# A change to a kernel

A Trainium2 kernel in raw Bass. Each change is traced through the code before it is run; then its result is given, and at the end why.

## The inputs

From the reference program:

~~~python
kernel_name = 'mk_audio_tower_d1_tok_audfeat1024_r4_a05583'
~~~

The reference program's inputs, by name, type and shape:

~~~text
x: float32 [64, 125, 128]
L0_tok_W: float32 [256, 256]
L0_tok_b: float32 [256]
L0_tok_gamma: float32 [256]
L0_tok_beta: float32 [256]
L0_attn_Wq: float32 [256, 256]
L0_attn_Wk: float32 [256, 256]
L0_attn_Wv: float32 [256, 256]
L0_attn_Wo: float32 [256, 256]
L0_ffn_router_w: float32 [256, 4]
L0_ffn_router_b: float32 [4]
L0_ffn_w1: float32 [4, 256, 1024]
L0_ffn_w3: float32 [4, 256, 1024]
L0_ffn_w2: float32 [4, 1024, 256]
~~~

## The kernel

This version passes the check below. Parts that the changes do not touch are left out, as marked.

~~~python
from contextlib import ExitStack
import concourse.bass as bass
from concourse import mybir
F32 = mybir.dt.float32
F32R = mybir.dt.float32r
I32 = mybir.dt.int32
U32 = mybir.dt.uint32
ALU = mybir.AluOpType
ACT = mybir.ActivationFunctionType
AX = mybir.AxisListType
CLIPS, SEQ, HEADS, HD = 64, 64, 16, 16
DM = HEADS * HD
TOKENS = CLIPS * SEQ
TILE = 128
PAIRS = TOKENS // (2 * TILE)
EXPERTS, FF = 4, 1024
KC = DM // 128
R = 32
# ... lines 19 to 33 left out
def constants():
# ... lines 35 to 43 left out
    clip = (p[:, None] // 64 == np.arange(2)).astype(np.float32)
# ... lines 45 to 55 left out
    put("eps_ln", 1e-5)
# ... lines 57 to 59 left out
def wait(eng, sem, value):
    if not isinstance(value, int) or value > 0:
        eng.wait_ge(sem, value)
def wait_apart(eng, passed, sem, value):
# ... lines 64 to 77 stand in the diff
            return ctx.enter_context(nc.sbuf_tensor(name, shape, dt))
        self.chosen = sb("chosen", [128, BLOCKS, EXPERTS])
        self.table = sb("table", [1, 2 * BLOCKS], I32)
        self.xg = sb("xg", [128, 4, ROW])
        self.wa = sb("wa", [128, FCH, 2, KC, 128])
# ... lines 83 to 98 left out
def attention_phase(nc, patches, w_tok, vecs, w_qkv, w_o, w_r, consts, w13, w2, out, rows, shared):
    with ExitStack() as ctx:
        def sb(name, shape, dt=F32):
            return ctx.enter_context(nc.sbuf_tensor(name, shape, dt))
        def sem(name):
            return ctx.enter_context(nc.semaphore(name))
# ... lines 105 to 113 left out
        vec = sb("vec", [128, 3, DM])
        rbias = sb("rbias", [128, EXPERTS])
        def k(name):
            return K[:, C[name][0]:C[name][1]]
        pt = sb("pt", [128, 2, KC, 128])
        y = sb("y", [128, 2, DM])
        yg = sb("yg", [128, 2, DM])
        st1 = sb("st1", [128, 2, 6])
        mv1 = sb("mv1", [128, 2, 2])
        sd1 = sb("sd1", [128, 2])
        rs1 = sb("rs1", [128, 2])
        st2 = sb("st2", [128, 2, 6])
        mv2 = sb("mv2", [128, 2, 2])
# ... lines 127 to 133 stand in the diff
        sq = sb("sq", [128, 2, 2 * DM])
        nrm = sb("nrm", [128, 2, 2, HEADS])
        aug = sb("aug", [128, 2, 2, HEADS, 2, R])
        xb = sb("xb", [128, 2, 2, 2, 2, HEADS])
        yb = sb("yb", [128, 2, 2, 2, 2, HEADS])
# ... lines 139 to 152 left out
        ath = sb("ath", [128, 2, 2, 2, 64], F32R)
        atl = sb("atl", [128, 2, 2, 2, 64], F32R)
        x2 = sb("x2", [128, 2, DM])
        st3 = sb("st3", [128, 2, 6])
        mv3 = sb("mv3", [128, 2, 2])
        sd3 = sb("sd3", [128, 2])
# ... lines 159 to 195 left out
        be = sb("be", [128, BLOCKS])
# ... lines 197 to 202 left out
        chosen = shared.chosen
        PS = ctx.enter_context(nc.psum_tensor("PS", [128, 8, 512], F32))
        M0, M1, M2, M3, P0, D0, D1, P1 = (PS[:, n, :] for n in range(8))
        DB, PB = (D0, D1), (P0, P1)
        def at_bank(u):
            return M1[:, u * 256:(u + 1) * 256].rearrange("p (c g q) -> p c g q", c=2, g=2)
        names = """const_in pt_in e_done y_ready st1_ready mv1_ready sd1_ready rs1_ready yn_ready yg_ready h_ready held_in
            st2_ready mv2_ready sd2_ready rs2_ready hn_ready ht_done hnT_ready hnTl_ready qk_done v_done sq_ready data_ready
            v_ready nrm_ready nq_ready aug_ready tk_done tka_ready tkb_ready tq_done tq_ready xy_done xs_hi xs_ready yh_ready yl_ready ybd_ready
            d_done p_done dist_ready den_ready dsum_ready ra_ready rb_ready c_ready ln_ready e_ready w_ready
            av_done rden_ready an_ready at_done at_ready atl_ready wo_done x2_ready st3_ready mv3_ready sd3_ready rs3_ready
            xn_ready xnt_done xnT_ready lg_done lg_ready gt_ready ge_ready rk_ready headready lm_ready ex_ready
            px_done px_ready gate_step gate_ready tok_step slot_step slot_ready out_stored
            zero_ready padzero_ready init_ready tab_step pad_ready padrow_ready tab_ready pad_out embed_in passed_pe passed_dve passed_pool""".split()
        S = {n: sem(n) for n in names}
# ... lines 218 to 220 left out
        def _(sp):
            for dst, src, ready in ((K[:, :], consts, "embed_in"), (wtok[:, :, :], w_tok, "embed_in"),
# ... lines 223 to 225 left out
                if ready == "const_in" and src is w_qkv:
                    sp.dma_start(pt[:, :, :, :], patches[0]).then_inc(S["pt_in"], 16)
                sp.dma_start(dst, src).then_inc(S[ready], 16)
            def write_padding():
                sp.wait_ge(S["pad_ready"], 1)
                sp.wait_ge(S["padrow_ready"], 1)
                for e in range(EXPERTS):
                    end = sp.value_load(padrow[0:1, e:e + 1], min_val=e * REGION, max_val=e * REGION + TOKENS - 2 * TILE)
                    for at, tiles in ((0, 4), (BLOCK, 2)):
                        sp.dma_start(rows[bass.ds(end + at, tiles * 128), :].rearrange("(s p) n -> p s n", p=128),
# ... lines 236 to 254 stand in the diff
            for c in range(EARLY):
                shared.load_wa(sp, w13, e, c)
            sp.wait_ge(S["out_stored"], 16 * PAIRS)
        @block.tensor
        def _(pe):
            pe.wait_ge(S["embed_in"], 16 * 3)
            def distances(a, u):
                if u == 1:
                    wait(pe, S["dist_ready"], 4 * a + 2)
                for j in range(8):
                    mm = pe.matmul(DB[j // 4][:, (j % 4) * 128:(j % 4 + 1) * 128], tk[:, u, j, :],
                                   tq[:, u, j, :, :].rearrange("p g q -> p (g q)"), start=True, stop=True)
                mm.then_inc(S["d_done"], 1)
            def densities(a, u, g):
                if u == 1:
                    wait(pe, S["den_ready"], 4 * a + 2 - g)
                wait(pe, S["ybd_ready"], 4 * a + 4 - 2 * g)
                own = slice(g * 8, g * 8 + 8)
                pe.matmul(PB[g][:, :], xs[:, u, :], ybdh[:, own, :].rearrange("p h q -> p (h q)"), start=True, stop=False)
                pe.matmul(PB[g][:, :], xs[:, u, :], ybdl[:, own, :].rearrange("p h q -> p (h q)"), start=False, stop=True)\
                  .then_inc(S["p_done"], 1)
            def project(f, u):
                for bank, n0, n1, done in ((2 * u, 0, 2 * DM, "qk_done"), (2 * u + 1, 2 * DM, 3 * DM, "v_done")):
                    for t, (x, w) in enumerate(((hnTh, wqkvh), (hnTh, wqkvl), (hnTl, wqkvh))):
                        if t == 2 and u == 0 and bank == 0:
                            wait(pe, S["hnTl_ready"], f + 1)
                        for c in range(KC):
# ... lines 282 to 297 stand in the diff
                if back:
                    wait(pe, S["v_ready"], 4 * i)
                    for u in range(2):
                        wait(pe, S["w_ready"], 2 * b + u + 1)
                        if u == 1:
                            wait(pe, S["xs_ready"], i + 1 if att else PAIRS)
                            wait(pe, S["yl_ready"], i + 1 if att else PAIRS)
                        for j in range(8):
                            bank = PS[:, 1 + 2 * u + j // 4, (j % 4) * 4 * VW:(j % 4 + 1) * 4 * VW]
                            mm = pe.matmul(bank, prob[:, u, j * 128:(j + 1) * 128],
                                           v[1 - par][:, u, j, :, :, :].rearrange("p a b c -> p (a b c)"),
                                           start=True, stop=True)
                        mm.then_inc(S["av_done"], 1)
                if att:
                    wait(pe, S["tq_ready"], 4 * a + 4)
# ... lines 313 to 319 stand in the diff
                    for u in range(2):
                        for c in range(2):
                            mm = pe.transpose(M1[:, (2 * u + c) * 128:(2 * u + c + 1) * 128],
                                              an[:, u, c, :, :].rearrange("p a b -> p (a b)"), k("ident"))
                    mm.then_inc(S["at_done"], 1)
                if att:
                    densities(a, 0, 0)
                if back:
                    wait(pe, S["at_ready"], 2 * i)
                    wait(pe, S["atl_ready"], 2 * i)
                    for u in range(2):
                        for t, (x, w) in enumerate(((ath, woh), (ath, wol), (atl, woh))):
                            for g in range(2):
# ... lines 333 to 358 stand in the diff
                        wait(pe, S["den_ready"], 4 * a + 4)
                    for u in range(2):
                        for c in range(KC):
                            mm = pe.transpose(P1[:, (2 * u + c) * 128:(2 * u + c + 1) * 128],
# ... lines 363 to 368 stand in the diff
                    for u in range(2):
                        for c in range(KC):
                            mm = pe.matmul(P1[:, u * 4:u * 4 + 4], xnT[:, u, c, :], wr[:, c, :],
                                           start=(c == 0), stop=(c == KC - 1))
                    mm.then_inc(S["lg_done"], 1)
                if front:
                    for u in range(2):
                        wait(pe, S["aug_ready"], 6 * (2 * f + u + 1))
                        wait(pe, S["data_ready"], 2 * (2 * f + u + 1))
                        wait(pe, S["sq_ready"], 2 * f + u + 1)
                        wait(pe, S["v_ready"], 4 * f + 2 * u + 2)
                        for m in range(8):
                            mm = pe.transpose(PS[:, 2 * u + m // 4, (m % 4) * 128:(m % 4 + 1) * 128],
                                              aug[:, u, 1, 2 * m:2 * m + 2, :, :].rearrange("p a b c -> p (a b c)"),
                                              k("ident"))
                        mm.then_inc(S["tk_done"], 1)
                        if att:
                            wait(pe, S["dist_ready"], 4 * a + 3 + u)
                        for m in range(8):
                            mm = pe.matmul(DB[u][:, m * 64:(m + 1) * 64],
                                           aug[:, u, 0, 2 * m:2 * m + 2, :, :].rearrange("p a b c -> p (a b c)"),
                                           k("fold"), start=True, stop=True)
                        mm.then_inc(S["tq_done"], 1)
                    wait_apart(pe, S["passed_pe"], S["den_ready"], 4 * a + 4 if att else 0)
# ... lines 393 to 395 left out
                    for u in range(2):
                        mm = pe.matmul(P0[:, 256:320], yb[:, u, :, :, :, :].rearrange("p s a b c -> p (s a b c)"),
                                       k("fold"), start=(u == 0), stop=(u == 1))
                    mm.then_inc(S["xy_done"], 1)
                if back:
# ... lines 401 to 404 left out
                    pe.matmul(P1[:, 24:32], k("ones"), msk, start=True, stop=True).then_inc(S["px_done"], 1)
            walk(pe, step)
        @block.vector
        def _(dve):
            dve.memset(aug[:, :, :, :, :, :], 0.0).then_inc(S["zero_ready"], 1)
# ... lines 410 to 415 left out
            for c in range(2):
                for u in range(2):
                    own = slice(64 * c, 64 * c + 64)
# ... lines 419 to 426 left out
            def stats(src, st, mv, p, n1, n2, ready, upto):
                dve.wait_ge(ready, upto)
                for u in range(2):
                    last = dve.bn_stats(st[:, u, :], src(u)).then_inc(S[n1], 1)
                wait_apart(dve, S["passed_dve"], S[n1], 2 * p + 2)
                for u in range(2):
                    last = dve.bn_aggr(mv[:, u, :], st[:, u, :]).then_inc(S[n2], 1)
            def inverse(sd, rs, p, n1, n2):
                dve.wait_ge(S[n1], p + 1)
                dve.reciprocal(rs[:, :], sd[:, :]).then_inc(S[n2], 1)
                dve.wait_ge(S[n2], p + 1)
            def densities(a, u):
                for half in (1, 0):
                    dve.wait_ge(S["p_done"], 4 * a + 2 * u + 2 - half)
                    if u == 0 and half == 1:
                        wait(dve, S["w_ready"], 2 * a)
                    dve.tensor_scalar(den[:, u, half * 512:(half + 1) * 512], PB[half][:, :], 1e-6, None,
                                      ALU.max).then_inc(S["den_ready"], 1)
            def add_density(a, u):
                dve.wait_ge(S["dist_ready"], 4 * a + 2 * u + 2)
                dve.wait_ge(S["den_ready"], 4 * a + 2 * u + 2)
                dve.tensor_tensor(dsum[:, u, :], dist[:, u, :], den[:, u, :], ALU.add).then_inc(S["dsum_ready"], 1)
            def probabilities(a, u):
# ... lines 450 to 452 left out
                dve.tensor_tensor(prob[:, u, :], dist[:, u, :], den[:, u, :], ALU.mult).then_inc(S["w_ready"], 1)
            def normalise(b, u):
                dve.wait_ge(S["av_done"], 2 * b + u + 1)
                for g in range(2):
                    own = slice(64 * g, 64 * g + 64)
                    den_ps = PS[own, 1 + 2 * u:3 + 2 * u, 0:16 * VW].rearrange(
                        "p k (j c d e) -> p k j c d e", j=4, c=2, d=2)[:, :, :, :, g, HD]
                    dve.reciprocal(rden[own, u, :, :, :], den_ps).then_inc(S["rden_ready"], 1)
                if u == 0:
                    wait(dve, S["at_done"], b)
                for g in range(2):
                    own = slice(64 * g, 64 * g + 64)
                    dve.wait_ge(S["rden_ready"], 4 * b + 2 * u + g + 1)
                    for q in range(2):
                        o_ps = PS[own, 1 + 2 * u + q, 0:16 * VW].rearrange(
                            "p (j c d e) -> p j c d e", j=4, c=2, d=2)[:, :, :, g, 0:HD]
# ... lines 469 to 474 stand in the diff
                dve.tensor_tensor(mg[:, :, :], ex[:, :, :], mask[par][:, :, :], ALU.mult).then_inc(S["gate_step"], 1)
                dve.wait_ge(S["gate_step"], g0 + 1)
                dve.tensor_reduce(s2[:, :], mg[:, :, :], AX.X, ALU.add).then_inc(S["gate_step"], 1)
# ... lines 478 to 480 left out
                dve.tensor_tensor(xrow[par][:, :, DM:DM + 4], mg[:, :, :],
                                  r2[:, :].unsqueeze(2).to_broadcast([128, 2, 4]), ALU.mult).then_inc(S["gate_step"], 1)
                dve.tensor_copy(xrow[par][:, :, DM + 4:DM + 5], tokno[:, :].unsqueeze(2)).then_inc(S["gate_step"], 1)
# ... lines 484 to 498 stand in the diff
                    dve.tensor_copy(wqkvh[:, :, :], wqkv[:, :, :]).then_inc(S["init_ready"], 1)
                    dve.tensor_copy(woh[:, :, :], wo[:, :, :]).then_inc(S["init_ready"], 1)
                    dve.wait_ge(S["init_ready"], 8)
                    dve.tensor_tensor(wqkvl[:, :, :], wqkv[:, :, :], wqkvh[:, :, :].bitcast(F32), ALU.subtract)\
# ... lines 503 to 514 stand in the diff
                if back:
                    for u in range(2):
                        dve.wait_ge(S["at_ready"], 2 * b + 2)
# ... lines 518 to 549 stand in the diff
                    wait(dve, S["scat_lo"], 32 * (i - 2))
                    for u in range(2):
                        dve.tensor_scalar(xrow[1 - par][:, u, 0:DM], x2[:, u, :], mv3[:, u, 0:1], rs3[:, u:u + 1],
                                          ALU.subtract, ALU.mult).then_inc(S["xn_ready"], 1)
# ... lines 554 to 589 stand in the diff
                                      rbias[:, :].unsqueeze(1).to_broadcast([128, 2, 4]), ALU.add).then_inc(S["lg_ready"], 1)
                    dve.wait_ge(S["lg_ready"], i)
                    g0 = 4 * b
                    for u in range(2):
                        other = lg[:, u, :].unsqueeze(1).to_broadcast([128, 4, 4])
                        this = lg[:, u, :].unsqueeze(2).to_broadcast([128, 4, 4])
                        dve.tensor_tensor(gt[:, u, :, :], other, this, ALU.is_gt).then_inc(S["gt_ready"], 1)
                        dve.tensor_tensor(ge[:, u, :, :], other, this, ALU.is_ge).then_inc(S["ge_ready"], 1)
                    dve.tensor_reduce(m1[:, :, 0], lg[:, :, :], AX.X, ALU.max).then_inc(S["rk_ready"], 1)
                    dve.wait_ge(S["gt_ready"], 4 * b + 2)
                    dve.wait_ge(S["ge_ready"], 4 * b + 2)
                    dve.tensor_tensor(gt[:, :, :, :].rearrange("p u i j -> p u (i j)"),
                                      gt[:, :, :, :].rearrange("p u i j -> p u (i j)"),
                                      k("after").unsqueeze(1).to_broadcast([128, 2, 16]), ALU.mult).then_inc(S["gt_ready"], 1)
                    dve.tensor_tensor(ge[:, :, :, :].rearrange("p u i j -> p u (i j)"),
                                      ge[:, :, :, :].rearrange("p u i j -> p u (i j)"),
                                      k("before").unsqueeze(1).to_broadcast([128, 2, 16]), ALU.mult).then_inc(S["ge_ready"], 1)
                    dve.wait_ge(S["gt_ready"], 4 * b + 3)
                    dve.wait_ge(S["ge_ready"], 4 * b + 3)
                    dve.tensor_tensor(gt[:, :, :, :], gt[:, :, :, :], ge[:, :, :, :], ALU.add).then_inc(S["gt_ready"], 1)
                    dve.wait_ge(S["rk_ready"], 2 * b + 1)
                    wait(dve, S["ex_ready"], b)
                    dve.tensor_tensor(lm[:, :, :], lg[:, :, :], m1[:, :, :].to_broadcast([128, 2, 4]), ALU.subtract)\
                       .then_inc(S["lm_ready"], 1)
                    dve.wait_ge(S["gt_ready"], 4 * b + 4)
                    dve.tensor_reduce(rk[:, :, :].rearrange("p u e -> p (u e)"),
                                      gt[:, :, :, :].rearrange("p u i j -> p (u i) j"), AX.X, ALU.add)\
                       .then_inc(S["rk_ready"], 1)
                    dve.wait_ge(S["rk_ready"], 2 * b + 2)
                    wait(dve, S["slot_ready"], 2 * (i - 2))
# ... lines 620 to 625 stand in the diff
                    dve.wait_ge(S["tk_done"], 2 * f + 1)
                    if att:
                        dve.wait_ge(S["d_done"], 2 * a + 2)
                    dve.tensor_copy(tk[:, 0, 4:8, :], M1[:, :].rearrange("p (m n) -> p m n", m=4))\
                       .then_inc(S["tkb_ready"], 1)
                if front:
                    dve.wait_ge(S["tk_done"], 2 * f + 2)
                    dve.tensor_copy(tk[:, 1, 4:8, :], M3[:, :].rearrange("p (m n) -> p m n", m=4))\
                       .then_inc(S["tkb_ready"], 1)
                    dve.wait_ge(S["xy_done"], f + 1)
# ... lines 636 to 646 left out
                    dve.tensor_tensor(yl[:, :], yT, yh[:, :].bitcast(F32), ALU.subtract).then_inc(S["yl_ready"], 1)
# ... lines 648 to 655 left out
            dve.wait_ge(S["slot_step"], 14 * (PAIRS - 1) + 4)
# ... lines 657 to 685 left out
        def _(act):
            act.wait_ge(S["embed_in"], 16 * 3)
            act.wait_ge(S["zero_ready"], 5)
            def deviation(mv, sd, p, eps, n1, n2, used):
                act.wait_ge(S[n1], 2 * p + 2)
                wait(act, S[used], p)
                act.activation(sd[:, :], mv[:, :, 1], ACT.Sqrt, bias=k(eps)).then_inc(S[n2], 1)
            def distances(a, u):
                act.wait_ge(S["d_done"], 2 * a + u + 1)
                for half in range(2):
                    if half == 0:
                        wait(act, S["w_ready"], 2 * a)
                    act.activation(dist[:, u, half * 512:(half + 1) * 512], DB[half][:, :], ACT.Relu)\
                       .then_inc(S["dist_ready"], 1)
            def roots(a, u):
                act.wait_ge(S["dsum_ready"], 2 * a + u + 1)
                act.activation(dist[:, u, :], dist[:, u, :], ACT.Sqrt).then_inc(S["ra_ready"], 1)
                act.activation(dsum[:, u, :], dsum[:, u, :], ACT.Sqrt).then_inc(S["rb_ready"], 1)
            def split(f, u):
                act.wait_ge(S["qk_done"], 2 * f + u + 1)
                wait(act, S["nrm_ready"], 2 * f + u - 1 if u else 2 * f)
                act.activation(sq[:, u, :], PS[:, 2 * u, :], ACT.Square).then_inc(S["sq_ready"], 1)
                if u == 0:
                    wait(act, S["tq_done"], 2 * f)
                for c in range(2):
                    own = slice(64 * c, 64 * c + 64)
                    act.activation(aug[own, u, :, :, c, 0:HD],
                                   PS[own, 2 * u, :].rearrange("p (a h e) -> p a h e", a=2, h=HEADS), ACT.Copy)\
                       .then_inc(S["data_ready"], 1)
# ... lines 715 to 719 left out
            def factors(f, a, u, att):
                act.wait_ge(S["tk_done"], 2 * f + u + 1)
                if att and u == 0:
                    act.wait_ge(S["d_done"], 2 * a + 2)
                act.activation(tk[:, u, 0:4, :].rearrange("p a b -> p (a b)"), PS[:, 2 * u, :], ACT.Copy)\
                   .then_inc(S["tka_ready"], 1)
                act.wait_ge(S["tq_done"], 2 * f + u + 1)
                for g in range(2):
# ... lines 728 to 758 stand in the diff
                    act.activation(xnT[:, :, :, :].rearrange("p a b c -> p (a b c)"), P1[:, :], ACT.Copy)\
# ... lines 760 to 765 stand in the diff
                if att:
                    weights(a, 0)
                if front:
                    factors(f, a, 0, att)
                if att:
                    weights(a, 1)
                if back:
# ... lines 773 to 777 left out
                if back:
                    act.wait_ge(S["px_done"], i)
                    wait(act, S["slot_ready"], 2 * b)
                    act.activation(px[:, :, :, :].rearrange("p a b c -> p (a b c)"), P1[:, 16:32], ACT.Copy)\
                       .then_inc(S["px_ready"], 1)
            walk(act, step)
        @block.gpsimd
        def _(pool):
            pool.wait_ge(S["embed_in"], 16 * 3)
            pool.memset(pad[:, :, :], 0.0).then_inc(S["padzero_ready"], 1)
            for s in range(2):
# ... lines 789 to 796 stand in the diff
                    pool.wait_ge(S["px_ready"], c + 1)
                    pool.wait_ge(S["headready"], c + 1)
                    def link(n, ins):
                        ins.then_inc(S["slot_step"], 1)
                        pool.wait_ge(S["slot_step"], s0 + n)
                    link(1, pool.tensor_tensor(slot[:, 0, :], px[:, 0, 0, :], base[:, :], ALU.add))
                    link(2, pool.tensor_tensor(mid[:, :], px[:, 1, 0, :], base[:, :], ALU.add))
                    link(3, pool.tensor_tensor(slot[:, 1, :], px[:, 0, 1, :], mid[:, :], ALU.add))
# ... lines 805 to 813 left out
                    link(10, pool.tensor_tensor(hi[:, :, :], t3[:, :, 0:1], t3[:, :, 1:2], ALU.add))
                    link(11, pool.tensor_tensor(hi[:, :, :], hi[:, :, :], t3[:, :, 2:3], ALU.add))
                    link(12, pool.tensor_tensor(t2[:, :, :], slot[:, :, 0:2], slot[:, :, 2:4], ALU.add))
                    link(13, pool.tensor_tensor(tot[:, :, :], t2[:, :, 0:1], t2[:, :, 1:2], ALU.add))
                    link(14, pool.tensor_tensor(lo[:, :, :], tot[:, :, :], hi[:, :, :], ALU.subtract))
                    wait(pool, S["scat_hi"], 32 * c)
                    wait_apart(pool, S["passed_pool"], S["scat_lo"], 32 * c)
# ... lines 821 to 835 stand in the diff
                        pool.wait_ge(S["pad_out"], 16 * (2 * EXPERTS + 1))
                    wait_apart(pool, S["passed_pool"], S["gate_step"], 5 * c + 5)
                    for u in range(2):
                        for ix, done in ((ihi, "scat_hi"), (ilo, "scat_lo")):
                            pool.indirect_dma_start(rows[:, :], bass.IndirectOffsetOnAxis(ap=ix[:, u, :], axis=0),
                                                    xrow[par][:, u, :], None).then_inc(S[done], 16)
                if att:
# ... lines 843 to 847 left out
                if front:
                    for g in (1, 0):
                        own = slice(g * 8, g * 8 + 8)
                        head = K[:, C["head"][0] + g * 8:C["head"][0] + g * 8 + 8].unsqueeze(2).to_broadcast([128, 8, 64])
                        for part, dst, ready in ((yh, ybdh, "yh_ready"), (yl, ybdl, "yl_ready")):
# ... lines 853 to 855 left out
                            pool.tensor_tensor(dst[:, own, :], part[:, :].bitcast(F32).unsqueeze(1).to_broadcast([128, 8, 64]),
                                               head, ALU.mult).then_inc(S["ybd_ready"], 1)
            walk(pool, step)
def mixture_phase(nc, rows, w13, w2, consts, out, shared):
    with ExitStack() as ctx:
        def sb(name, shape, dt=F32):
            return ctx.enter_context(nc.sbuf_tensor(name, shape, dt))
        def sem(name):
            return ctx.enter_context(nc.semaphore(name))
        ident = sb("identb", [128, 128])
# ... lines 866 to 882 left out
        PS = ctx.enter_context(nc.psum_tensor("PB", [128, 8, 512], F32))
        names = """ident_in gsel_ready gsum_ready gate_ready tok_ready t_done xh_ready xl_ready wah_ready wal_ready wbh_ready
            wbl_ready h1_done h3_done act1_ready hid_ready hh_ready hl_ready o_done oy_act oy_dve added passed_pool""".split()
        S = {n: sem(n) for n in names}
# ... lines 887 to 944 left out
        def _(pe):
            pe.wait_ge(S["ident_in"], 16)
            def transpose_x(i):
# ... lines 948 to 950 left out
                for c in range(KC):
                    for r in range(4):
                        mm = pe.transpose(PS[:, T + c, r * 128:(r + 1) * 128], xg[:, r, c * 128:(c + 1) * 128],
                                          ident[:, :])
                mm.then_inc(S["t_done"], 1)
            def hidden(i, par, c):
# ... lines 957 to 961 left out
                for w, (bank, used, done) in enumerate(((H1, "act1_ready", "h1_done"), (H3, "hid_ready", "h3_done"))):
                    wait(pe, S[used], n - 1)
                    for m in range(KC):
                        for t, (a, b) in enumerate(((wah, xh[par]), (wah, xl[par]), (wal, xh[par]))):
                            mm = pe.matmul(PS[:, bank + c % 2, :], a[:, c, w, m, :], b[:, m, :],
                                           start=(m == 0 and t == 0), stop=(m == KC - 1 and t == 2))
                    mm.then_inc(S[done], 1)
            def output(i, c):
# ... lines 970 to 977 left out
                for r in range(4):
                    for t, (a, b) in enumerate(((hh, wbh), (hh, wbl), (hl, wbh))):
                        mm = pe.matmul(PS[:, O + r // 2, (r % 2) * DM:(r % 2 + 1) * DM],
# ... lines 981 to 1171 left out
~~~

## The check

Each version is built for the chip and then run in the instruction-level simulator with its race detector on. The run must end, and the outputs must be finite and agree with the reference within bounds. A version can fail by a data race, a semaphore race, a deadlock, NaN or inf, wrong values, a read of memory that it has not written, or a refusal by the build. The simulator fills memory that was never written with NaN and refuses most reads of bytes that still belong to an earlier tile. The race detector takes semaphore waits and drains, with what follows from them, as order. Queue order serves between TensorE's matmuls and transposes, except in the row-tile case below; on another engine it does not order a compute instruction's write after an earlier compute instruction's read, whatever the distance. It also counts as data races, when nothing orders them, two engines on one PSUM bank and 32-partition quadrant, reads included; two matmuls from different row tiles of one tiling mode into one bank and quadrant; and two Pool instructions in which different Q7 cores both read or both write the same 16 partitions, the cores being counted from each operand's start partition. A wait on an engine's compute instruction covers its earlier compute instructions. Most reads of SBUF or PSUM bytes last written under another tensor's name are refused, padding included.

## Change 1, to the kernel above

~~~diff
--- before.py
+++ after.py
@@ -64,14 +64,16 @@
     wait(eng, sem, value)
     eng.sem_inc(passed, 1)
 def walk(eng, step):
+    def stages(i):
+        return (0 <= i + 2 < PAIRS, 0 <= i + 1 < PAIRS, 0 <= i < PAIRS, 0 <= i - 1 < PAIRS, 0 <= i - 2)
     first, last = 4, PAIRS - 3
-    for i in range(-1, first):
-        step(i, i % 2, i + 1 < PAIRS, 0 <= i, 1 <= i, 2 <= i)
+    for i in range(-2, first):
+        step(i, i % 2, *stages(i))
     with eng.Fori(0, (last - first + 1) // 2) as n:
         for s in range(2):
-            step(2 * n + first + s, (first + s) % 2, True, True, True, True)
+            step(2 * n + first + s, (first + s) % 2, True, True, True, True, True)
     for i in range(last + 1, PAIRS + 2):
-        step(i, i % 2, i + 1 < PAIRS, i < PAIRS, i < PAIRS + 1, True)
+        step(i, i % 2, *stages(i))
 class Shared:
     def __init__(self, nc, ctx):
         def sb(name, shape, dt=F32):
@@ -127,7 +129,7 @@
         sd2 = sb("sd2", [128, 2])
         rs2 = sb("rs2", [128, 2])
         h = [sb(f"h{s}", [128, 2, DM]) for s in range(2)]
-        held = sb("held", [128, 2, DM])
+        held = [sb(f"held{s}", [128, 2, DM]) for s in range(2)]
         hn = sb("hn", [128, 2, DM])
         hnTh = sb("hnTh", [128, 2, KC, 128], F32R)
         hnTl = sb("hnTl", [128, 2, KC, 128], F32R)
@@ -236,19 +238,20 @@
                                      pad[:, 0:tiles, :]).then_inc(S["pad_out"], 16)
                 sp.dma_start(rows[EXPERTS * REGION:EXPERTS * REGION + BLOCK, :].rearrange("(s p) n -> p s n", p=128),
                              pad[:, :, :]).then_inc(S["pad_out"], 16)
-            def step(i, par, front, att, back, route):
+            def step(i, par, embed, front, att, back, route):
                 if isinstance(i, int) and i == PAIRS:
                     write_padding()
-                if front and not (isinstance(i, int) and i < 0):
-                    wait(sp, S["e_done"], i + 1)
-                    sp.dma_start(pt[:, :, :, :], patches[i + 1]).then_inc(S["pt_in"], 16)
+                if embed and not (isinstance(i, int) and i < -1):
+                    wait(sp, S["e_done"], i + 2)
+                    sp.dma_start(pt[:, :, :, :], patches[i + 2]).then_inc(S["pt_in"], 16)
+                if att:
+                    wait(sp, S["h_ready"], i + 1)
+                    wait(sp, S["x2_ready"], i - 1)
+                    sp.dma_start(held[par][:, :, :], h[par][:, :, :]).then_inc(S["held_in"], 16)
                 if back:
                     wait(sp, S["x2_ready"], i)
                     sp.dma_start(out[bass.ds((i - 1) * 256, 256), :].rearrange("(u p) n -> p u n", p=128),
                                  x2[:, :, :]).then_inc(S["out_stored"], 16)
-                if att:
-                    wait(sp, S["h_ready"], i + 1)
-                    sp.dma_start(held[:, :, :], h[par][:, :, :]).then_inc(S["held_in"], 16)
             walk(sp, step)
             sp.wait_ge(S["tab_ready"], 1)
             e = shared.expert(sp, 0)
@@ -282,16 +285,26 @@
                             mm = pe.matmul(PS[:, bank, 0:n1 - n0], x[:, u, c, :], w[:, c, n0:n1],
                                            start=(t == 0 and c == 0), stop=(t == 2 and c == KC - 1))
                     mm.then_inc(S[done], 1)
-            def step(i, par, front, att, back, route):
-                f, a, b = i + 1, i, i - 1
-                if front:
-                    wait(pe, S["pt_in"], 16 * (f + 1))
+            def step(i, par, embed, front, att, back, route):
+                g, f, a, b = i + 2, i + 1, i, i - 1
+                if embed:
+                    wait(pe, S["pt_in"], 16 * (g + 1))
+                    wait(pe, S["y_ready"], g)
                     wait(pe, S["tka_ready"], 2 * f - 1)
                     for u in range(2):
                         for c in range(KC):
                             mm = pe.matmul(M0[:, u * DM:(u + 1) * DM], pt[:, u, c, :], wtok[:, c, :],
                                            start=(c == 0), stop=(c == KC - 1))
                     mm.then_inc(S["e_done"], 1)
+                if front:
+                    wait(pe, S["hn_ready"], 2 * f + 2)
+                    wait(pe, S["px_ready"], i - 1)
+                    wait(pe, S["den_ready"], 4 * i)
+                    for u in range(2):
+                        for c in range(KC):
+                            mm = pe.transpose(P1[:, (2 * u + c) * 128:(2 * u + c + 1) * 128],
+                                              hn[:, u, c * 128:(c + 1) * 128], k("ident"))
+                    mm.then_inc(S["ht_done"], 1)
                 if att or back:
                     wait(pe, S["tka_ready"], 2 * (i + 1) if att else 2 * PAIRS)
                     wait(pe, S["tkb_ready"], 2 * (i + 1) if att else 2 * PAIRS)
@@ -313,7 +326,10 @@
                     distances(a, 0)
                     wait(pe, S["xs_ready"], a + 1)
                     wait(pe, S["yl_ready"], a + 1)
-                    wait(pe, S["px_ready"], i - 1)
+                    if front:
+                        wait(pe, S["hnTl_ready"], f + 1)
+                    else:
+                        wait(pe, S["px_ready"], i - 1)
                     densities(a, 0, 1)
                 if back:
                     wait(pe, S["an_ready"], 8 * i)
@@ -333,26 +349,18 @@
                                 mm = pe.matmul(M2[:, u * DM:(u + 1) * DM], x[:, u, g, :, :].rearrange("p c q -> p (c q)"),
                                                w[:, g, :], start=(t == 0 and g == 0), stop=(t == 2 and g == 1))
                     mm.then_inc(S["wo_done"], 1)
-                if att:
-                    distances(a, 1)
-                if front:
-                    wait(pe, S["hn_ready"], 2 * f + 2)
-                    for u in range(2):
-                        for c in range(KC):
-                            mm = pe.transpose(M3[:, (2 * u + c) * 128:(2 * u + c + 1) * 128],
-                                              hn[:, u, c * 128:(c + 1) * 128], k("ident"))
-                    mm.then_inc(S["ht_done"], 1)
-                if att:
-                    densities(a, 1, 1)
-                    densities(a, 1, 0)
                 if front:
                     wait(pe, S["hnT_ready"], f + 1)
                     if isinstance(i, int) and i < 0:
                         pe.wait_ge(S["const_in"], 16 * 4)
                         pe.wait_ge(S["init_ready"], 10)
-                    if back:
-                        wait(pe, S["x2_ready"], i)
+                    if embed:
+                        wait(pe, S["y_ready"], g + 1)
                     project(f, 0)
+                if att:
+                    distances(a, 1)
+                    densities(a, 1, 1)
+                    densities(a, 1, 0)
                 if back:
                     wait(pe, S["xn_ready"], 2 * i)
                     if att:
@@ -363,6 +371,8 @@
                                               xrow[1 - par][:, u, c * 128:(c + 1) * 128], k("ident"))
                     mm.then_inc(S["xnt_done"], 1)
                 if front:
+                    if back:
+                        wait(pe, S["x2_ready"], i)
                     project(f, 1)
                 if back:
                     wait(pe, S["xnT_ready"], i)
@@ -469,6 +479,35 @@
                         dst = an[own, u, :, 4 * q:4 * q + 4, :].rearrange("p c j e -> p j c e")
                         dve.tensor_tensor(dst, o_ps, rden[own, u, q, :, :].unsqueeze(3).to_broadcast([64, 4, 2, HD]),
                                           ALU.mult).then_inc(S["an_ready"], 1)
+            def project_out(f, u, par):
+                dve.wait_ge(S["v_done"], 2 * f + u + 1)
+                for c in range(2):
+                    own = slice(64 * c, 64 * c + 64)
+                    dve.tensor_copy(v[1 - par][own, u, :, c, :, 0:HD],
+                                    PS[own, 2 * u + 1, 0:DM].rearrange("p (j g e) -> p j g e", j=8, g=2))\
+                       .then_inc(S["v_ready"], 1)
+                dve.wait_ge(S["sq_ready"], 2 * f + u + 1)
+                if u == 0:
+                    wait(dve, S["xy_done"], f)
+                dve.tensor_reduce(nrm[:, u, :, :].rearrange("p a b -> p (a b)"),
+                                  sq[:, u, :].rearrange("p (a e) -> p a e", e=HD), AX.X, ALU.add)\
+                   .then_inc(S["nrm_ready"], 1)
+                dve.wait_ge(S["nrm_ready"], 2 * f + u + 1)
+                dve.tensor_scalar(nrm[:, u, 0, :], nrm[:, u, 0, :], 0.25, None, ALU.mult).then_inc(S["nq_ready"], 1)
+                dve.wait_ge(S["nq_ready"], 2 * f + u + 1)
+                nq = nrm[:, u, 0, :].unsqueeze(2).to_broadcast([128, HEADS, 2])
+                nk = nrm[:, u, 1, :].unsqueeze(2).to_broadcast([128, HEADS, 2])
+                clip = k("clip").unsqueeze(1).to_broadcast([128, HEADS, 2])
+                neg = k("negclip").unsqueeze(1).to_broadcast([128, HEADS, 2])
+                dve.tensor_tensor(aug[:, u, 0, :, :, HD], nq, clip, ALU.mult).then_inc(S["aug_ready"], 1)
+                dve.tensor_tensor(aug[:, u, 1, :, :, HD + 1], nk, clip, ALU.mult).then_inc(S["aug_ready"], 1)
+                for copy in range(2):
+                    dve.scalar_tensor_tensor(out=xb[:, u, copy, u, :, :].rearrange("p c h -> p h c"), in0=nk,
+                                             scalar=1.0, in1=neg, op0=ALU.subtract, op1=ALU.mult)\
+                       .then_inc(S["aug_ready"], 1)
+                    dve.scalar_tensor_tensor(out=yb[:, u, copy, u, :, :].rearrange("p c h -> p h c"), in0=nq,
+                                             scalar=1.0, in1=neg, op0=ALU.subtract, op1=ALU.mult)\
+                       .then_inc(S["aug_ready"], 1)
             def gates(c, par):
                 g0 = 5 * c
                 dve.wait_ge(S["ex_ready"], c + 1)
@@ -484,15 +523,15 @@
                 dve.wait_ge(S["gate_step"], g0 + 5)
                 dve.tensor_scalar(tokno[:, :], tokno[:, :], 256.0, None, ALU.add).then_inc(S["tok_step"], 1)
                 dve.wait_ge(S["tok_step"], c + 1)
-            def step(i, par, front, att, back, route):
-                f, a, b = i + 1, i, i - 1
-                if front:
-                    dve.wait_ge(S["e_done"], f + 1)
-                    wait(dve, S["yn_ready"], 2 * f)
+            def step(i, par, embed, front, att, back, route):
+                g, f, a, b = i + 2, i + 1, i, i - 1
+                if embed:
+                    dve.wait_ge(S["e_done"], g + 1)
+                    wait(dve, S["yg_ready"], g)
                     dve.tensor_tensor(y[:, :, :], M0[:, :].rearrange("p (u n) -> p u n", u=2),
                                       vec[:, 0:1, :].to_broadcast([128, 2, DM]), ALU.add).then_inc(S["y_ready"], 1)
-                    stats(lambda u: y[:, u, :], st1, mv1, f, "st1_ready", "mv1_ready", S["y_ready"], f + 1)
-                if isinstance(i, int) and i < 0:
+                    stats(lambda u: y[:, u, :], st1, mv1, g, "st1_ready", "mv1_ready", S["y_ready"], g + 1)
+                if isinstance(i, int) and i < -1:
                     dve.wait_ge(S["const_in"], 16 * 4)
                     dve.tensor_scalar(wqkv[:, :, 0:DM], wqkv[:, :, 0:DM], -2.0, None, ALU.mult).then_inc(S["init_ready"], 1)
                     dve.wait_ge(S["init_ready"], 6)
@@ -503,12 +542,16 @@
                        .then_inc(S["init_ready"], 1)
                     dve.tensor_tensor(wol[:, :, :], wo[:, :, :], woh[:, :, :].bitcast(F32), ALU.subtract)\
                        .then_inc(S["init_ready"], 1)
+                if front:
+                    dve.wait_ge(S["hnT_ready"], f + 1)
+                    dve.tensor_tensor(hnTl[:, :, :, :].rearrange("p a b c -> p (a b c)"), P1[:, :],
+                                      hnTh[:, :, :, :].rearrange("p a b c -> p (a b c)").bitcast(F32), ALU.subtract)\
+                       .then_inc(S["hnTl_ready"], 1)
                 if back:
                     normalise(b, 0)
                     normalise(b, 1)
-                if front:
-                    inverse(sd1, rs1, f, "sd1_ready", "rs1_ready")
-                    wait(dve, S["yg_ready"], f)
+                if embed:
+                    inverse(sd1, rs1, g, "sd1_ready", "rs1_ready")
                     for u in range(2):
                         dve.tensor_scalar(y[:, u, :], y[:, u, :], mv1[:, u, 0:1], rs1[:, u:u + 1], ALU.subtract,
                                           ALU.mult).then_inc(S["yn_ready"], 1)
@@ -518,32 +561,20 @@
                         dve.tensor_tensor(atl[:, u, :, :, :].rearrange("p g c q -> p c g q"), at_bank(u),
                                           ath[:, u, :, :, :].bitcast(F32).rearrange("p g c q -> p c g q"), ALU.subtract)\
                            .then_inc(S["atl_ready"], 1)
+                if att:
+                    densities(a, 0)
+                    add_density(a, 0)
                 if route:
                     gates(i - 2, par)
-                if front:
-                    stats(lambda u: h[1 - par][:, u, :], st2, mv2, f, "st2_ready", "mv2_ready", S["h_ready"], f + 1)
-                if att:
-                    densities(a, 0)
-                if front:
-                    inverse(sd2, rs2, f, "sd2_ready", "rs2_ready")
-                    wait(dve, S["ht_done"], f)
-                    for u in range(2):
-                        dve.tensor_scalar(hn[:, u, :], h[1 - par][:, u, :], mv2[:, u, 0:1], rs2[:, u:u + 1],
-                                          ALU.subtract, ALU.mult).then_inc(S["hn_ready"], 1)
                 if back:
                     dve.wait_ge(S["wo_done"], i)
                     wait(dve, S["out_stored"], 16 * (i - 1))
                     dve.wait_ge(S["held_in"], 16 * i)
-                    dve.tensor_tensor(x2[:, :, :], M2[:, :].rearrange("p (u n) -> p u n", u=2), held[:, :, :],
+                    dve.tensor_tensor(x2[:, :, :], M2[:, :].rearrange("p (u n) -> p u n", u=2), held[1 - par][:, :, :],
                                       ALU.add).then_inc(S["x2_ready"], 1)
                     stats(lambda u: x2[:, u, :], st3, mv3, b, "st3_ready", "mv3_ready", S["x2_ready"], i)
                 if front:
-                    dve.wait_ge(S["hnT_ready"], f + 1)
-                    dve.tensor_tensor(hnTl[:, :, :, :].rearrange("p a b c -> p (a b c)"), M3[:, :],
-                                      hnTh[:, :, :, :].rearrange("p a b c -> p (a b c)").bitcast(F32), ALU.subtract)\
-                       .then_inc(S["hnTl_ready"], 1)
-                if att:
-                    add_density(a, 0)
+                    project_out(f, 0, par)
                 if back:
                     inverse(sd3, rs3, b, "sd3_ready", "rs3_ready")
                     wait(dve, S["scat_hi"], 32 * (i - 2))
@@ -554,36 +585,10 @@
                 if att:
                     densities(a, 1)
                     add_density(a, 1)
-                if front:
-                    for u in range(2):
-                        dve.wait_ge(S["v_done"], 2 * f + u + 1)
-                        for c in range(2):
-                            own = slice(64 * c, 64 * c + 64)
-                            dve.tensor_copy(v[1 - par][own, u, :, c, :, 0:HD],
-                                            PS[own, 2 * u + 1, 0:DM].rearrange("p (j g e) -> p j g e", j=8, g=2))\
-                               .then_inc(S["v_ready"], 1)
-                        dve.wait_ge(S["sq_ready"], 2 * f + u + 1)
-                        if u == 0:
-                            wait(dve, S["xy_done"], f)
-                        dve.tensor_reduce(nrm[:, u, :, :].rearrange("p a b -> p (a b)"),
-                                          sq[:, u, :].rearrange("p (a e) -> p a e", e=HD), AX.X, ALU.add)\
-                           .then_inc(S["nrm_ready"], 1)
-                        dve.wait_ge(S["nrm_ready"], 2 * f + u + 1)
-                        dve.tensor_scalar(nrm[:, u, 0, :], nrm[:, u, 0, :], 0.25, None, ALU.mult).then_inc(S["nq_ready"], 1)
-                        dve.wait_ge(S["nq_ready"], 2 * f + u + 1)
-                        nq = nrm[:, u, 0, :].unsqueeze(2).to_broadcast([128, HEADS, 2])
-                        nk = nrm[:, u, 1, :].unsqueeze(2).to_broadcast([128, HEADS, 2])
-                        clip = k("clip").unsqueeze(1).to_broadcast([128, HEADS, 2])
-                        neg = k("negclip").unsqueeze(1).to_broadcast([128, HEADS, 2])
-                        dve.tensor_tensor(aug[:, u, 0, :, :, HD], nq, clip, ALU.mult).then_inc(S["aug_ready"], 1)
-                        dve.tensor_tensor(aug[:, u, 1, :, :, HD + 1], nk, clip, ALU.mult).then_inc(S["aug_ready"], 1)
-                        for copy in range(2):
-                            dve.scalar_tensor_tensor(out=xb[:, u, copy, u, :, :].rearrange("p c h -> p h c"), in0=nk,
-                                                     scalar=1.0, in1=neg, op0=ALU.subtract, op1=ALU.mult)\
-                               .then_inc(S["aug_ready"], 1)
-                            dve.scalar_tensor_tensor(out=yb[:, u, copy, u, :, :].rearrange("p c h -> p h c"), in0=nq,
-                                                     scalar=1.0, in1=neg, op0=ALU.subtract, op1=ALU.mult)\
-                               .then_inc(S["aug_ready"], 1)
+                if embed:
+                    stats(lambda u: h[par][:, u, :], st2, mv2, g, "st2_ready", "mv2_ready", S["h_ready"], g + 1)
+                if front:
+                    project_out(f, 1, par)
                 if back:
                     dve.wait_ge(S["lg_done"], i)
                     dve.tensor_tensor(lg[:, :, :], P1[:, 0:8].rearrange("p (u e) -> p u e", u=2),
@@ -620,6 +625,12 @@
                     dve.tensor_scalar(mask[1 - par][:, :, :], rk[:, :, :], 1.5, None, ALU.is_lt).then_inc(S["headready"], 1)
                     dve.tensor_copy(ge[:, 0, 0, 0:1], k("one")).then_inc(S["ge_ready"], 1)
                     dve.wait_ge(S["ge_ready"], 4 * b + 4)
+                if embed:
+                    inverse(sd2, rs2, g, "sd2_ready", "rs2_ready")
+                    wait(dve, S["ht_done"], g)
+                    for u in range(2):
+                        dve.tensor_scalar(hn[:, u, :], h[par][:, u, :], mv2[:, u, 0:1], rs2[:, u:u + 1],
+                                          ALU.subtract, ALU.mult).then_inc(S["hn_ready"], 1)
                 if att:
                     probabilities(a, 0)
                 if front:
@@ -728,31 +739,31 @@
                     own = slice(64 * g, 64 * g + 64)
                     act.activation(tq[own, u, :, g, :], DB[u][own, :].rearrange("p (m q) -> p m q", m=8),
                                    ACT.Copy).then_inc(S["tq_ready"], 1)
-            def step(i, par, front, att, back, route):
-                f, a, b = i + 1, i, i - 1
-                if front:
-                    deviation(mv1, sd1, f, "eps_tok", "mv1_ready", "sd1_ready", "rs1_ready")
+            def step(i, par, embed, front, att, back, route):
+                g, f, a, b = i + 2, i + 1, i, i - 1
+                if front:
+                    act.wait_ge(S["ht_done"], f + 1)
+                    wait(act, S["v_done"], 2 * f)
+                    act.activation(hnTh[:, :, :, :].rearrange("p a b c -> p (a b c)"), P1[:, :], ACT.Copy)\
+                       .then_inc(S["hnT_ready"], 1)
+                if embed:
+                    deviation(mv1, sd1, g, "eps_tok", "mv1_ready", "sd1_ready", "rs1_ready")
                 if att:
                     distances(a, 0)
                 if back:
                     act.wait_ge(S["at_done"], i)
                     wait(act, S["wo_done"], b)
                     for u in range(2):
-                        act.activation(ath[:, u, :, :, :].rearrange("p g c q -> p c g q"), at_bank(u), ACT.Copy).then_inc(S["at_ready"], 1)
-                if front:
-                    deviation(mv2, sd2, f, "eps_ln", "mv2_ready", "sd2_ready", "rs2_ready")
-                    act.wait_ge(S["ht_done"], f + 1)
-                    wait(act, S["v_done"], 2 * f)
-                    act.activation(hnTh[:, :, :, :].rearrange("p a b c -> p (a b c)"), M3[:, :], ACT.Copy)\
-                       .then_inc(S["hnT_ready"], 1)
+                        act.activation(ath[:, u, :, :, :].rearrange("p g c q -> p c g q"), at_bank(u), ACT.Copy)\
+                           .then_inc(S["at_ready"], 1)
+                if att:
+                    roots(a, 0)
+                if front:
+                    split(f, 0)
+                if back:
+                    deviation(mv3, sd3, b, "eps_ln", "mv3_ready", "sd3_ready", "rs3_ready")
                 if att:
                     distances(a, 1)
-                if back:
-                    deviation(mv3, sd3, b, "eps_ln", "mv3_ready", "sd3_ready", "rs3_ready")
-                if att:
-                    roots(a, 0)
-                if front:
-                    split(f, 0)
                 if back:
                     act.wait_ge(S["xnt_done"], i)
                     wait(act, S["lg_done"], b)
@@ -760,6 +771,8 @@
                        .then_inc(S["xnT_ready"], 1)
                 if att:
                     roots(a, 1)
+                if embed:
+                    deviation(mv2, sd2, g, "eps_ln", "mv2_ready", "sd2_ready", "rs2_ready")
                 act.preload_act_table_set("natural_log_exp_and_others")
                 if front:
                     split(f, 1)
@@ -789,8 +802,8 @@
                 pool.memset(xrow[s][:, :, DM + 4:ROW], 0.0).then_inc(S["padzero_ready"], 1)
             pool.wait_ge(S["padzero_ready"], 3)
             pool.tensor_copy(pad[:, :, DM + 4:DM + 5], k("dump").unsqueeze(2)).then_inc(S["pad_ready"], 1)
-            def step(i, par, front, att, back, route):
-                f, a, b = i + 1, i, i - 1
+            def step(i, par, embed, front, att, back, route):
+                g, f, a, b = i + 2, i + 1, i, i - 1
                 if route:
                     c = i - 2
                     s0 = 14 * c
@@ -821,15 +834,14 @@
                     pool.tensor_copy(ihi[:, :, :], hi[:, :, :]).then_inc(S["slot_ready"], 1)
                     pool.tensor_copy(ilo[:, :, :], lo[:, :, :]).then_inc(S["slot_ready"], 1)
                     pool.wait_ge(S["slot_ready"], 2 * c + 2)
-                if front:
-                    pool.wait_ge(S["yn_ready"], 2 * f + 2)
-                    wait(pool, S["h_ready"], f)
+                if embed:
+                    pool.wait_ge(S["yn_ready"], 2 * g + 2)
                     pool.tensor_tensor(yg[:, :, :], y[:, :, :], vec[:, 1:2, :].to_broadcast([128, 2, DM]), ALU.mult)\
                         .then_inc(S["yg_ready"], 1)
-                    pool.wait_ge(S["yg_ready"], f + 1)
-                    if back:
-                        pool.wait_ge(S["held_in"], 16 * i)
-                    pool.tensor_tensor(h[1 - par][:, :, :], yg[:, :, :], vec[:, 2:3, :].to_broadcast([128, 2, DM]),
+                    pool.wait_ge(S["yg_ready"], g + 1)
+                    wait(pool, S["hn_ready"], 2 * (g - 1))
+                    wait(pool, S["held_in"], 16 * (g - 1))
+                    pool.tensor_tensor(h[par][:, :, :], yg[:, :, :], vec[:, 2:3, :].to_broadcast([128, 2, DM]),
                                        ALU.add).then_inc(S["h_ready"], 1)
                 if route:
                     if isinstance(c, int) and c == PAIRS - 1:
~~~

### Trace

1. Hunks in order.
- `walk`: steps run from -2 with an `embed` stage (g=i+2).
- `held` becomes two buffers.
- SP: `patches[i+2]` is loaded, and the `held_in` copy moves ahead of the out store and waits `x2_ready` i-1.
- PE: the embedding goes to M0 for g. The hn transposes move from M3 to P1 at the head of the step, and `project(f, 0)` precedes `distances(a, 1)`.
- DVE: `project_out` is split per u. hnTl reads P1 early, and the statistics and hn of g come late.
- ACT: reordered, with hnTh read from P1 first.
- Pool: works on g and writes `h[par]`. Its wait on `h_ready` is removed, and waits on `hn_ready` and `held_in` are added.

2. Loop bounds. PAIRS=16, first=4, last=13, so the loop covers 4..13, an even ten steps. At 13, g=15 is still valid. At 14 embed is false, at 15 front is false, and 16 and 17 drain. The stages match the constants `True` in the loop.

3. M0. Does the embedding overwrite live data? It waits `tka_ready` 2f-1 = 2i+1, which is the u=0 factor copy of pair i out of M0. `project(f, 0)` then waits `y_ready` g+1, after the DVE has read the embedding. At i=-1 the embedding of g=1 waits `y_ready` 1. M0 is closed by those two waits.

4. P1. The hn transposes wait `px_ready` i-1 and `den_ready` 4i, so the last px copy and density read are past. `densities(a,0,1)` waits `hnTl_ready` f+1. That DVE read itself waited `hnT_ready`, so the ACT read is covered too. At i=15 the else branch waits `px_ready` 14, and `den_ready` 4i was waited by `wait_apart` in step 14.

5. M1, M2 and M3. `project(f, 0)` writes M1 after `at_ready` 2i and `atl_ready` 2i. `project(f, 1)` writes M2 and M3 after `x2_ready` i, with `an_ready` 8i earlier for M3. No bank conflict appears here.

6. Deadlock, middle trip. ACT `split(f,0)` needs `project(f, 0)`, which the PE issues before `distances(a, 1)`. That needs hnTh (first on ACT) and hnTl (early on DVE). DVE `project_out(f, 0)` needs only `split(f,0)`. The PE's xn transposes need xn and `den_ready` 4a+4, and the density matmuls for u=1 stand before them. DVE stats of h wait `h_ready` g+1. Pool gets there through `yn_ready` and through `held_in` 16(g-1) = 16(i+1), which SP issues at step i before its `x2_ready` i wait. No cycle is visible.

7. Removed wait on Pool. `wait(pool, S["h_ready"], f)` protected yg: the h add reads it and the next yg write follows on the same engine. Is that write now unordered? Pool waits `yn_ready` 2g+2. The DVE raises it at step i after its step i-1 stats waited `h_ready` g. The order holds transitively. For y, `yg_ready` g on the DVE replaces the older waits and implies them.

8. h, mv2 and hn reuse. `h[par]` is overwritten after `hn_ready` 2(g-1) and `held_in` 16(g-1), which cover the normalisation and the copy of pair g-2. mv2 is rewritten after the DVE waited `hnT_ready` f+1, which implies `hn_ready` 2f+2. hn is rewritten after `ht_done` g. All three are closed.

9. held buffer. `held[par]` last held pair i-2, read by the x2 add at step i-1, and SP waits `x2_ready` i-1. Those bytes are safe to overwrite.

10. The `held_in` count is another matter. Can copies i-1 and i be in flight together? The old order put the copy after `x2_ready` i. The x2 add at step i waits `dve.wait_ge(S["held_in"], 16 * i)`, so copies 0..i-1 had finished before copy i was issued. The new wait is `x2_ready` i-1, whose add waited `held_in` 16(i-1): only copies 0..i-2.

11. Other edges into SP between the two issues, tried at the first trip. SP step 0 issues copy 0 and has no back. Step 1 waits `e_done` 3, then `h_ready` 2, then `x2_ready` 0, which is skipped.
- `e_done` 3 is the PE embedding of g=2 at step 0. It waits `pt_in`, `y_ready` 2 and `tka_ready` 1. `y_ready` 2 comes from DVE step -1, and none of these follows a `held_in` wait.
- `h_ready` 2 is Pool's g=1, with `held_in` 16·0, so no wait.

Copy 1 may therefore be issued with copy 0 unfinished.

12. Middle trip. `h_ready` i+1 comes from Pool g=i, which waited `held_in` 16(i-1). `e_done` i+2 is PE step i-1, which precedes Pool's wait for 16i. SP's step i-1 back wait is also `x2_ready` i-1. The DVE wait for `h_ready` i+2, which would imply 16i, comes after that x2 add. The gap repeats on every trip.

13. Who waits on the ambiguous value? Pool at step 0 waits `held_in` 16 before writing `h[0]`, and DVE at step 1 waits 16 before reading `held[0]`. Either could be met by increments of copy 1, wholly or in part. The Trainium skill's DMA page states this case: when two DMAs in flight share a semaphore, the later one's early completions can fill the earlier one's count, and issue from one queue does not order completions. The separate `held` buffers do not separate the semaphore.

14. Other DMA counts. `pt_in` is issued only after the embedding that waited on the previous load. `out_stored` is chained by the DVE's wait for 16(i-1) before x2. Both remain single in flight at their waits.

15. Weighing. Banks, step bounds and engine order close on the printed lines. The `held_in` fault is structural from steps 0 and 1. If actual timing finishes copy 0 early the values would come out right, but the detector looks at order, and nothing printed orders copy 0's increment before copy 1's. The forecast is a semaphore race on `held_in`, with a data race on `held` or `h` as its possible companion.

Verdict before the run: it fails with a semaphore race (chance of passing: 13 in 100).

### Result

The version failed with a semaphore race.

~~~text
SemaphoreRace: Pool (I-3992) waits for semaphore $130 held_in >= 16, which can be met by SP (I-65) (incremented it to 16) and also by SP (I-69) (incremented it to 32): on hardware the wait may pass after either.
~~~

## Trying a fix

Step 10 found this fault. SP (I-65) is copy 0, raising `held_in` to 16; SP (I-69) is copy 1, raising it to 32; Pool's wait is for 16·(g-1) at g=2. Copy i must be issued only once `held_in` has reached 16·i, which orders it for Pool and DVE alike.

~~~diff
--- before.py
+++ after.py
@@ -248,4 +248,5 @@
                     wait(sp, S["h_ready"], i + 1)
                     wait(sp, S["x2_ready"], i - 1)
+                    wait(sp, S["held_in"], 16 * i)
                     sp.dma_start(held[par][:, :, :], h[par][:, :, :]).then_inc(S["held_in"], 16)
                 if back:
~~~

Every `held_in` increment of copy i now follows the full count of copies 0 to i-1, so neither Pool's 16·(g-1) nor the DVE's 16·i can be met by a later copy. SP waits only for a DMA it has already issued, so no engine cycle arises. The counts stay as they were, and the copy still precedes the out store. The remaining risk is a second fault in the reordered P1, `h` or `hn` paths that this race hid. Chance of passing: 82 in 100.

The patched version passed the check.

The run confirms that SP's wait for `held_in` 16·i before copy i removes the race, and no other fault showed; the patched version was not run on a chip. It is a cure: each copy's increments now follow the full count of the earlier ones. It gives up the overlap of two copies. Waiting there for `x2_ready` i would also order them, but puts the copy behind that add again.

## Why change 1 failed

The deciding rule is in the message and on the Trainium skill's DMA page: where two DMAs on one semaphore can be in flight together, a wait that counts only the earlier one can be filled by the later one's increments. Before the change, SP's wait for `x2_ready` i, ahead of the copy, kept them apart.

A chip can be harmed: partial completions from copy 1 may fill the count, so Pool overwrites `h[0]` under copy 0's read, or the DVE reads a stale `held[0]`.

The trace in hindsight. The forecast was right. Steps 10 and 11 decided it, and step 13 named the Pool wait for 16 that the message reports.

Step 8 is false where it says of h, mv2 and hn "All three are closed": the h overwrite rests on `held_in` 16(g−1), which at step 0 is 16 and can also be met by copy 1, as step 13 later shows. mv2 and hn do close. Step 9 holds for the read that it names, but that copy i−2 has itself landed in `held[par]` rests on the same ambiguous count: at step 2 the add behind `x2_ready` 1 waited `held_in` 16, which copy 1 can meet. Step 6 is false where it says that `project_out(f, 0)` "needs only" `split(f,0)`: it also waits `v_done` 2f+1 and `xy_done` f, which close no cycle. Step 3 is loose where it closes M0 by two waits: at step 14 there is no embedding, and `project(f, 0)` rests on the PE's wait for `tka_ready` 2(i+1), while the later transposes into M0 rest on `sq_ready` and `data_ready`. Step 1 is loose where it calls Pool's `held_in` wait added: the earlier kernel had `pool.wait_ge(S["held_in"], 16 * i)` there, which the new wait replaces.

The result settles the doubt over the semaphore. The companion data race of step 15 was not reported, and the patched version, in which the count is unambiguous, passed without one.

To carry over. When a DMA issue is moved ahead of a wait that implied the previous DMA's completion, check whether two DMAs on one semaphore can now be in flight while a wait counts only the earlier one. Doubling the destination buffer does not separate their counts.
